# A change to a kernel

A Trainium2 kernel in raw Bass. Each change is traced through the code before it is run; then its result is given, and at the end why.

## The inputs

From the reference program:

~~~python
kernel_name = 'mk_cond_seq_d2_seqx_r2_79ede9'
~~~

The reference program's inputs, by name, type and shape:

~~~text
x: float32 [64, 128, 512]
cond_2048: float32 [64, 1024]
mask_BxSx1_fk1: float32 [64, 128, 1]
mask_BxS_ff1: float32 [64, 128]
L0_cond_ln_w: float32 [512]
L0_cond_ln_b: float32 [512]
L0_cond_Wq: float32 [512, 512]
L0_cond_bq: float32 [512]
L0_cond_Wk: float32 [512, 512]
L0_cond_bk: float32 [512]
L0_cond_Wv: float32 [512, 512]
L0_cond_bv: float32 [512]
L0_cond_W_emb: float32 [1024, 1024]
L0_cond_b_emb: float32 [1024]
L0_cond_ln2_w: float32 [512]
L0_cond_ln2_b: float32 [512]
L0_cond_W_out: float32 [512, 512]
L0_cond_b_out: float32 [512]
L1_cond_norm_w: float32 [512]
L1_cond_norm_b: float32 [512]
L1_cond_q_w: float32 [512, 512]
L1_cond_q_b: float32 [512]
L1_cond_k_w: float32 [512, 512]
L1_cond_k_b: float32 [512]
L1_cond_v_w: float32 [512, 512]
L1_cond_v_b: float32 [512]
L1_cond_emb_w: float32 [1024, 1024]
L1_cond_emb_b: float32 [1024]
L1_cond_sb_norm_w: float32 [512]
L1_cond_sb_norm_b: float32 [512]
L1_cond_out_w: float32 [512, 512]
L1_cond_out_b: float32 [512]
~~~

## The kernel

This version passes the check below. Parts that the changes do not touch are left out, as marked.

~~~python
from contextlib import ExitStack
from itertools import islice, zip_longest
import concourse.bass as bass
from concourse import mybir
F32 = mybir.dt.float32
F32R = mybir.dt.float32r
ALU = mybir.AluOpType
ACT = mybir.ActivationFunctionType
AX_X = mybir.AxisListType.X
P = 128
PAIR = 2
# ... lines 12 to 17 stand in the diff
    return pair * per + k
def f32(ap):
    return ap.bitcast(F32)
# ... lines 21 to 25 left out
def build(nc, T, out):
    x_d, cond_d = T["x"], T["cond_2048"]
    B, S, D = x_d.shape
    TE = cond_d.shape[1]
    NP = B // PAIR
    C = D // P
# ... lines 32 to 37 left out
    mask_d = nc.dram_tensor("mask_parts", [2, 2, B, S], F32).ap()
    root = ExitStack()
    with root:
        def sem(name):
            return root.enter_context(nc.semaphore(name))
        def sb(name, shape, dt=F32):
            return root.enter_context(nc.sbuf_tensor(name, shape, dt))
        ps = [root.enter_context(nc.psum_tensor(f"bank{i}", [P, 512], F32)) for i in range(8)]
        m = Tiles()
        m.w_hi = sb("w_hi", [P, 4, C, D], F32R)
        m.w_lo = sb("w_lo", [P, 4, C, D], F32R)
        m.ident = sb("ident", [P, P])
# ... lines 50 to 52 left out
        m.vec = sb("vec", [P, 64])
        m.mask_col = sb("mask_col", [P, 2, B])
        m.mask_off = sb("mask_off", [P, B])
# ... lines 56 to 58 left out
        m.eps = sb("eps", [P, 2])
        m.neg_half = sb("neg_half", [P, 2])
        m.chunk_of = sb("chunk_of", [P, 32])
        m.seen = sb("seen", [P, 1])
# ... lines 63 to 65 left out
        m.xT_hi = sb("xT_hi", [P, C, PAIR, P], F32R)
        m.xT_lo = sb("xT_lo", [P, C, PAIR, P], F32R)
# ... lines 68 to 81 left out
        m.x1 = halves(m.ends, "p (b d) -> p b d", b=PAIR)[1]
        m.v_bias_flat = sb("v_bias", [P, PAIR * D])
        m.v_bias = m.v_bias_flat[:].rearrange("p (b d) -> p b d", b=PAIR)
# ... lines 85 to 93 stand in the diff
        m.allocate = sb
# ... lines 95 to 101 stand in the diff
            vec_rows[name] = (at, n)
            at += n
        def vcol(name, c):
            r = vec_rows[name][0] + c
# ... lines 106 to 112 stand in the diff
        s1 = {n: sem("l1_" + n) for n in (
            "stats", "var", "var_eps", "rstd", "xn", "xT_ps", "xT_hi", "xT_lo", "masks", "v_bias",
            "x_biased", "qk_ps", "k", "q", "masks_in", "v_ps", "v", "s_ps", "top", "prob", "pT_ps", "pT",
            "yT_ps", "yT", "y_ps", "p_sum", "y", "y_stats", "y_var", "y_var_eps", "y_rstd", "z", "z_ps",
            "gains", "g", "tanh", "silu", "h_hi", "h_lo", "o_ps", "out", "g_last", "stored0", "stored1", "raw0", "raw1", "raw2", "raw3",
            "rows_in", "part_ps", "part", "scaled", "sum_ps", "bias", "hi", "lo_qk", "lo_vo")}
        e = [{n: sem(f"l{l}_emb_{n}") for n in ("in0", "in1", "in2", "in3", "ps", "rows", "T_ps", "scale",
                                                 "done")} for l in range(2)]
        emb_w = (T["L0_cond_W_emb"], T["L1_cond_emb_w"])
# ... lines 122 to 128 left out
        opening = first_steps(nc, m, s0, ps, T, sem, emb[0], x_d, x_in[0], mask_d, vec_rows, vcol, B, D, C, KE)
        second = layer1(nc, m, s0, s1, ps, T, emb[1], x1_d, out, x_in[1], mask_d, vec_rows, vcol, B, NP, D, C, HC,
                        H1, D1)
        layer0(nc, root, m, s0, s1, ps, T, emb[0], opening, second, x_d, x1_d, x_in[0], mask_d, B, NP, D, C, H0, D0)
def first_steps(nc, m, s, ps, T, sem, emb, x_d, x_in, mask_d, vec_rows, vcol, B, D, C, KE):
    Q, K, V, O = range(4)
    BQ, BV, BO = range(3)
# ... lines 136 to 143 stand in the diff
    mask_hi = h_flat[:, 0:2 * P].rearrange("b (l t) -> b l t", l=2)
    mask_lo = h_flat[:, 2 * P:4 * P].rearrange("b (l t) -> b l t", l=2)
    cond = m.v1[0:B, :]
    cond_tanh = m.z_flat[0:B, :]
# ... lines 148 to 155 stand in the diff
    X_BANKS = (6, 7)
# ... lines 157 to 181 stand in the diff
        for dst, src in loads:
            sp.dma_start(dst, src).then_inc(small_in, 16)
        load_rows(sp, x_d, m.xr, 0, 0, x_in)
        for n in WEIGHTS:
            sp.dma_start(raw[n], T["L0_cond_" + names[n]].rearrange("(c p) n -> p c n", p=P)).then_inc(raw_in[n], 16)
            if n == K:
                sp.dma_start(cond, T["cond_2048"]).then_inc(cond_in, 16)
        for k, name in ((BQ, "L0_cond_bq"), (BV, "L0_cond_bv"), (BO, "L0_cond_b_out")):
# ... lines 190 to 202 stand in the diff
        pool.wait_ge(made, ZEROED)
        nc.gpsimd.affine_select(out=m.ident[:], in_=m.ident[:], compare_op=ALU.not_equal, fill=1.0, base=0,
# ... lines 205 to 216 stand in the diff
        nc.gpsimd.memset(att[0:64, :, :, P:P + 1], 1.0)
        nc.gpsimd.memset(att[64:128, :, :, P + 1:P + 2], 1.0).then_inc(s["preset"], 1)
        pool.wait_ge(s["preset"], 2)
        pool.wait_ge(s["var"], 1)
        nc.gpsimd.tensor_tensor(m.ve[:], m.mv[:, :, 1], m.eps[:], ALU.add).then_inc(s["var_eps"], 1)
        pool.wait_ge(s["var_eps"], 1)
        nc.gpsimd.tensor_tensor(m.rstd[:], m.ve[:], m.neg_half[:], ALU.pow).then_inc(s["rstd"], 1)
# ... lines 224 to 229 stand in the diff
        for c in range(C):
            nc.gpsimd.tensor_tensor(m.w_lo[:, O, c, :], raw[O][:, c, :], f32(m.w_hi[:, O, c, :]),
                                    ALU.subtract).then_inc(s["out_lo"], 1)
        pool.wait_ge(s["out_lo"], C)
        yield
    def scalar(act):
        def high(n):
            act.wait_ge(raw_in[n], 16)
            if n == O:
                nc.scalar.activation(m.w_hi[:, n], raw[n], ACT.Copy).then_inc(s["split_hi"], C)
            else:
                for c in range(C):
                    nc.scalar.activation(m.w_hi[:, n, c, :], raw[n][:, c, :], ACT.Copy,
                                         scale=vcol("L0_cond_ln_w", c)).then_inc(s["split_hi"], 1)
        def part(k):
            act.wait_ge(part_ps, k + 1)
            if k == 2:
# ... lines 247 to 265 stand in the diff
            act.wait_ge(s["xT_ps"], b + 1)
            nc.scalar.activation(m.xT_hi[:, :, b, :], ps[X_BANKS[b]][:, :].rearrange("p (c t) -> p c t", c=C),
                                 ACT.Copy).then_inc(s["xT_hi"], 1)
        part(0)
# ... lines 270 to 272 left out
        part(1)
        high(V)
        high(O)
        part(2)
        act.wait_ge(cond_ps, 1)
# ... lines 278 to 284 stand in the diff
        def low(n, chunks):
            for c in chunks:
                dve.wait_ge(s["split_hi"], WEIGHTS.index(n) * C + c + 1)
                last = nc.vector.scalar_tensor_tensor(m.w_lo[:, n, c, :], raw[n][:, c, :], vcol("L0_cond_ln_w", c),
                                                      f32(m.w_hi[:, n, c, :]), ALU.mult, ALU.subtract)
# ... lines 290 to 292 left out
        dve.wait_ge(mask_ps, 1)
        nc.vector.tensor_scalar(mask_in, mask_in, -1.0, 1.0, ALU.mult, ALU.add).then_inc(mask_step, 1)
        dve.wait_ge(mask_step, 1)
        nc.vector.tensor_scalar(mask_in, mask_in, BIG, None, ALU.mult).then_inc(mask_step, 1)
        dve.wait_ge(mask_step, 2)
        nc.vector.reduce_max(mask_top, mask_in, AX_X).then_inc(mask_step, 1)
        dve.wait_ge(mask_step, 3)
        for n in range(2):
            last = nc.vector.tensor_scalar(mask_in[:, n, :], mask_in[:, n, :], mask_top[:, n:n + 1], None, ALU.subtract)
        last.then_inc(mask_step, 1)
        dve.wait_ge(mask_step, 4)
        nc.vector.tensor_copy(mask_hi, mask_in).then_inc(mask_step, 1)
        dve.wait_ge(mask_step, 5)
        nc.vector.tensor_tensor(mask_lo, mask_in, f32(mask_hi), ALU.subtract).then_inc(mask_step, 1)
# ... lines 307 to 309 left out
        dve.wait_ge(made, IDENT)
        nc.vector.reduce_sum(m.chunk_of[:], m.ident[:].rearrange("p (a r) -> p r a", a=4), AX_X)\
            .then_inc(s["key_bias"], 1)
        dve.wait_ge(s["stats"], PAIR)
        dve.wait_ge(made, CONSTS)
# ... lines 315 to 318 left out
        dve.wait_ge(vec_ready, 1)
        dve.wait_ge(s["rstd"], 1)
        for b in range(PAIR):
            nc.vector.tensor_scalar(m.xn[:, b], m.xr[:, 0, b], m.mv[:, b, 0:1], m.rstd[:, b:b + 1], ALU.subtract,
                                    ALU.mult).then_inc(s["xn"], 1)
        low(K, range(C))
        for b in range(PAIR):
# ... lines 326 to 339 stand in the diff
        yield
        for k, n in ((1, BQ), (2, BV)):
            dve.wait_ge(small_in3, 48)
            dve.wait_ge(sum_ps, k + 1)
            nc.vector.tensor_tensor(m.bias_all[:, n, :], ps[SUM_BANKS[k]][:, :], m.bias_all[:, n, :],
                                    ALU.add).then_inc((s["q_bias"], s["bias_v"])[k - 1], 1)
# ... lines 346 to 348 left out
    def tensor(pe):
        def part(k):
            n = PARTS[k]
            pe.wait_ge(raw_in[n], 16)
            for c in range(C):
                last = nc.tensor.matmul(ps[PART_BANKS[k]][32 * c:32 * c + 32, :],
                                        vcol("L0_cond_ln_b", c).broadcast_to([P, 32]), raw[n][:, c, :], start=True,
                                        stop=True, tile_position=(0, 32 * c))
# ... lines 357 to 367 stand in the diff
        pe.wait_ge(mask_step, 4)
        nc.tensor.transpose(ps[2][:, 0:B], mask_in[:, 1, :], m.ident[0:B, 0:B]).then_inc(mask_ps, 1)
        for b in range(PAIR):
            pe.wait_ge(s["xn"], b + 1)
            for c in range(C):
                last = nc.tensor.transpose(ps[X_BANKS[b]][:, c * P:(c + 1) * P], m.xn[:, b, c * P:(c + 1) * P],
                                           m.ident[:])
            last.then_inc(s["xT_ps"], 1)
        pe.wait_ge(vec_ready, 2)
# ... lines 377 to 379 left out
        pe.wait_ge(s["key_bias"], 1)
        total(0)
        yield
        pe.wait_ge(mask_off_ready, 1)
        part(1)
        yield
        total(1)
        part(2)
        pe.wait_ge(cond_step, 1)
        pe.wait_ge(s["xT_lo"], PAIR)
        for k in range(KE):
# ... lines 391 to 397 stand in the diff
        pe.wait_ge(s["q_bias"], 1)
        total(2)
        yield
        pe.wait_ge(s["bias_v"], 1)
        pe.wait_ge(cond_ready, 1)
# ... lines 403 to 408 stand in the diff
        self.nc, self.s, self.w, self.cond_T = nc, s, w, cond_T
        self.half_gain, self.half_shift, self.ident = half_gain, half_shift, ident
        self.bias, self.norm_gain, self.norm_shift = columns
        self.B, self.D, self.C, self.KE = B, D, C, KE
        self.wide = 2 * D // self.PARTS
    def room(self, parts, spare):
        B, C, D = self.B, self.C, self.D
        self.parts = [r.rearrange("p (k f) -> p k f", k=self.KE) for r in parts]
        self.rows = spare[:, 0:D]
# ... lines 418 to 423 left out
    def products(self, pe, bank):
        last = None
        for q in range(0, self.PARTS, 2):
            for t in range(2):
                pe.wait_ge(self.s[f"in{q + t}"], 16)
            at = q // 2 * self.wide
# ... lines 430 to 436 left out
    def copy_rows(self, dve, bank):
        dve.wait_ge(self.s["ps"], 1)
        self.nc.vector.tensor_copy(self.rows, bank[:, :]).then_inc(self.s["rows"], 1)
    def turned(self, pe, bank):
        pe.wait_ge(self.s["rows"], 1)
# ... lines 442 to 444 left out
    def leave_bank(self, dve, bank):
        nc, B, C = self.nc, self.B, self.C
        dve.wait_ge(self.s["T_ps"], 1)
        for c in range(C):
            at = (c % 2) * P + (c // 2) * B
# ... lines 450 to 453 left out
    def gains(self, dve):
        nc, C = self.nc, self.C
# ... lines 456 to 463 left out
        nc.vector.tensor_scalar(self.half_shift, self.shift, 0.5, None, ALU.mult).then_inc(self.s["done"], 1)
# ... lines 465 to 469 left out
def project_features(nc, w_hi, w_lo, m, f, a_hi, a_lo, dst, C, first, last=True):
    fs = slice(f * P, (f + 1) * P)
    for c in range(C):
        yield nc.tensor.matmul(dst, w_hi[:, m, c, fs], a_hi[:, c], start=(first and c == 0), stop=False)
        yield nc.tensor.matmul(dst, w_hi[:, m, c, fs], a_lo[:, c], start=False, stop=False)
        yield nc.tensor.matmul(dst, w_lo[:, m, c, fs], a_hi[:, c], start=False, stop=(last and c == C - 1))
def turn_halves(nc, ident, banks, blocks):
    half = P // 2
    for n, src in enumerate(blocks):
        for r in range(2):
            rows = slice(half * r, half * r + half)
# ... lines 481 to 483 left out
def run(steps):
    last = None
    for last in steps:
        pass
    return last
# ... lines 489 to 494 left out
def bodies(eng, NP, body, before=None):
# ... lines 496 to 506 left out
def layer0(nc, ctx, m, s, s1, ps, T, emb, opening, second, x_d, x1_d, x_in, mask_d, B, NP, D, C, H, DH):
    Q, K, V, O = range(4)
    BQ, BV, BO = range(3)
    HB = 2
    DV = DH + 1
    DY = P + HB
    HALF = P // 2
    A_BANKS, O_BANKS, Y_BANKS = (6, 2), (4, 0), ((5, 1), (6, 7))
    X_BANKS, KEY_BANKS, QUERY_BANKS = (2, 3), (6, 7), (0, 1)
    w_hi, w_lo, ident, bias_all, mask_col, xr = m.w_hi, m.w_lo, m.ident, m.bias_all, m.mask_col, m.xr
    half_gain, half_shift, eps, neg_half, seen = m.half_gain, m.half_shift, m.eps, m.neg_half, m.seen
    xn, xT_hi, xT_lo, stats, mv, ve, rstd = m.xn, m.xT_hi, m.xT_lo, m.stats, m.mv, m.ve, m.rstd
    z, g, th, hs, h_hi, h_lo, x1, v_bias, mask_now = m.z, m.g, m.th, m.hs, m.h_hi, m.h_lo, m.x1, m.v_bias, m.mask_now
    def sb(name, shape):
        return ctx.enter_context(nc.sbuf_tensor(name, shape, F32))
    n = PAIR * D
    k_exp = m.heads[:, 0:n].rearrange("p (c b t) -> p c b t", c=C, b=PAIR)
    q_exp = m.heads[:, n:2 * n].rearrange("p (b d) -> p b d", b=PAIR)
    qT = m.heads[:, 2 * n:3 * n].rearrange("p (b c t) -> p b c t", b=PAIR, c=C)
    k_rows = m.heads[:, 3 * n:4 * n].rearrange("p (b c t) -> p b c t", b=PAIR, c=C)
# ... lines 527 to 534 stand in the diff
    q_sum = sb("q_sum", [P, PAIR, H])
    stats_y = sb("stats_y", [P, PAIR, 6])
    mv_y = sb("mv_y", [P, PAIR, 2])
# ... lines 538 to 541 left out
    LAST_O_BANKS = (5, 7)
    block = ctx.enter_context(nc.Block())
    @block.sync
# ... lines 545 to 555 stand in the diff
                sp.dma_start(x1_d[prev * PAIR + b], x1[:, b]).then_inc(stored, 16)
        def body(i, first, more, last):
            if not first:
# ... lines 559 to 568 stand in the diff
                sp.wait_ge(emb.s["ps"], 1)
                for n, name in enumerate(("q_w", "k_w", "v_w", "out_w")):
                    sp.dma_start(m.raw[n], T["L1_cond_" + name].rearrange("(c p) n -> p c n", p=P))\
                        .then_inc(s1[f"raw{n}"], 16)
                for n, name in ((3, "v_b"), (4, "out_b")):
                    sp.dma_start(bias_all[:, n, :], T["L1_cond_" + name].rearrange("(o d) -> o d", o=1)
                                 .broadcast_to([P, D])).then_inc(s1["rows_in"], 16)
        bodies(sp, NP, body)
        next(following)
# ... lines 578 to 581 left out
    def _(pool):
        start = opening["gpsimd"](pool)
        next(start)
        following = second["gpsimd"](pool)
        def inverse_root(n, var, e, to, var_eps_sem, rstd_sem, pair):
            nc.gpsimd.tensor_tensor(e[:], var[:, :, 1], eps[:], ALU.add).then_inc(var_eps_sem, 1)
            pool.wait_ge(var_eps_sem, seq(1, pair, 1))
            nc.gpsimd.tensor_tensor(to[:], e[:], neg_half[:], ALU.pow).then_inc(rstd_sem, 1)
        def end(prev):
            pool.wait_ge(s["y_var"], seq(1, prev, 1))
            inverse_root(0, mv_y, ve_y, rstd_y, s["y_var_eps"], s["y_rstd"], prev)
# ... lines 593 to 598 stand in the diff
        def low_parts(prev):
            for b in range(PAIR):
                pool.wait_ge(s["h_hi"], seq(PAIR, prev, b + 1))
                nc.gpsimd.tensor_tensor(h_lo[:, :, b, :], hs[:, b], f32(h_hi[:, :, b, :]),
                                        ALU.subtract).then_inc(s["h_lo"], 1)
        def residual(pair, slot):
            pool.wait_ge(s["xn"], seq(PAIR, pair, PAIR))
            for b in range(PAIR):
                last = nc.gpsimd.tensor_tensor(xr[:, slot, b], xr[:, slot, b], bias_all[:, BO, :], ALU.add)
            last.then_inc(s["x_biased"], 1)
        def value_bias(pair, first):
# ... lines 610 to 613 left out
            nc.gpsimd.tensor_copy(mask_now[:], mask_col[:, 0, bass.ds(pair * PAIR, PAIR)]).then_inc(s["masks"], 1)
            pool.wait_ge(s["masks"], seq(1, pair, 1))
            for b in range(PAIR):
                last = nc.gpsimd.tensor_tensor(v_bias[:, b], bias_all[:, BV, :],
                                               mask_now[:, b:b + 1].broadcast_to([P, D]), ALU.mult)
            last.then_inc(s["v_bias"], 1)
# ... lines 620 to 625 stand in the diff
                next(following)
            if first:
                residual(0, 0)
# ... lines 629 to 631 left out
            if not last:
                residual(i + 1, (i + 1) % RING)
# ... lines 634 to 644 left out
    def _(dve):
# ... lines 646 to 648 left out
        following = second["vector"](dve)
        def row_stats(pair, slot):
            dve.wait_ge(x_in, seq(16, pair, 16))
            for b in range(PAIR):
                nc.vector.bn_stats(stats[:, b], xr[:, slot, b]).then_inc(s["stats"], 1)
# ... lines 654 to 663 left out
        def x_low(pair):
            for r in range(2):
                rows = slice(HALF * r, HALF * r + HALF)
                dve.wait_ge(s["xT_hi"], seq(2, pair, r + 1))
                nc.vector.tensor_tensor(xT_lo[:, :, :, rows],
                                        ps[X_BANKS[r]][:, :].rearrange("p (c b t) -> p c b t", c=C, b=PAIR),
                                        f32(xT_hi[:, :, :, rows]), ALU.subtract).then_inc(s["xT_lo"], 1)
# ... lines 671 to 675 left out
        def end_silus(prev):
            for b in range(PAIR):
                dve.wait_ge(s["tanh"], seq(PAIR, prev, b + 1))
                nc.vector.scalar_tensor_tensor(hs[:, b], th[:, b], 1.0, g[:, b], ALU.add,
                                               ALU.mult).then_inc(s["silu"], 1)
        def end_add(prev, slot, b, bank):
            if isinstance(prev, int) and prev > 0 and b == 0:
                dve.wait_ge(stored, seq(16 * PAIR, prev - 1, 16 * PAIR))
            dve.wait_ge(s["o_ps"], seq(PAIR, prev, b + 1))
            dve.wait_ge(s["x_biased"], seq(1, prev, 1))
# ... lines 686 to 695 stand in the diff
            nc.vector.tensor_tensor(q_exp[:, b], ps[2 + b][:, :], bias_all[:, BQ, :], ALU.add).then_inc(s["q"], 1)
            dve.wait_ge(s["q"], seq(PAIR, i, b + 1))
            nc.vector.reduce_max(q_max[:, b], q3, AX_X).then_inc(s["q_max"], 1)
            dve.wait_ge(s["q_max"], seq(PAIR, i, b + 1))
            nc.vector.tensor_tensor(q3, q3, q_max[:, b].unsqueeze(2).broadcast_to([P, H, DH]),
                                    ALU.subtract).then_inc(s["q_less"], 1)
        def values(i, b):
            dve.wait_ge(s["v_bias"], seq(1, i, 1))
            dve.wait_ge(s["v_ps"], seq(PAIR, i, b + 1))
            nc.vector.scalar_tensor_tensor(v[:, b, :, 0:DH], ps[4 + b][:, :].rearrange("p (h d) -> p h d", h=H),
                                           mask_now[:, b:b + 1], v_bias[:, b].rearrange("p (h d) -> p h d", h=H),
                                           ALU.mult, ALU.add).then_inc(s["v"], 1)
# ... lines 708 to 713 left out
        def weights_of(i):
            for b in range(PAIR):
# ... lines 716 to 719 left out
                for r in range(2):
                    rows = slice(DH * r, DH * r + DH)
# ... lines 722 to 803 left out
    def _(act):
        def x_high(pair):
            act.wait_ge(s["xT_ps"], seq(PAIR, pair, PAIR))
            for r in range(2):
                nc.scalar.activation(xT_hi[:, :, :, HALF * r:HALF * r + HALF],
                                     ps[X_BANKS[r]][:, :].rearrange("p (c b t) -> p c b t", c=C, b=PAIR),
                                     ACT.Copy).then_inc(s["xT_hi"], 1)
        def key_exps(i):
            for j in range(2):
# ... lines 813 to 820 stand in the diff
            act.wait_ge(s["q_less"], seq(PAIR, i, b + 1))
            nc.scalar.activation(q_exp[:, b], q_exp[:, b], ACT.Exp).then_inc(s["q_exp"], 1)
        def gates(prev, some):
            act.wait_ge(s["gains"], seq(1, prev, 1))
            for b in some:
                act.wait_ge(s["z_ps"], seq(PAIR, prev, b + 1))
                for c in range(C):
                    last = nc.scalar.activation(g[:, b, c, :], ps[6 + b][:, c * P:(c + 1) * P], ACT.Identity,
                                                scale=gains[:, 0, c, b:b + 1], bias=gains[:, 1, c, b:b + 1])
# ... lines 830 to 834 left out
        def h_high(prev):
            for b in range(PAIR):
                act.wait_ge(s["silu"], seq(PAIR, prev, b + 1))
                nc.scalar.activation(h_hi[:, :, b, :], hs[:, b], ACT.Copy).then_inc(s["h_hi"], 1)
        def query_T(i):
            act.wait_ge(s["q_tr"], seq(1, i, 1))
            for r in range(2):
                nc.scalar.activation(qT[:, :, :, HALF * r:HALF * r + HALF],
                                     ps[QUERY_BANKS[r]][:, :].rearrange("p (b c t) -> p b c t", b=PAIR, c=C),
                                     ACT.Copy).then_inc(s["qT"], 1)
        emit(opening["scalar"](act))
        following = second["scalar"](act)
# ... lines 847 to 875 left out
    def _(pe):
# ... lines 877 to 879 left out
        following = second["tensor"](pe)
# ... lines 881 to 890 left out
        def out_rows(prev, b, bank):
            pe.wait_ge(s["h_lo"], seq(PAIR, prev, b + 1))
            done = None
            for done in project_rows(nc, w_hi, w_lo, O, h_hi, h_lo, b, ps[bank], C):
                yield
            done.then_inc(s["o_ps"], 1)
        def keys_turned():
            banks = [ps[n] for n in KEY_BANKS]
            turn_halves(nc, ident, banks, [k_exp[:, c, b, :] for b in range(PAIR) for c in range(C)])\
                .then_inc(s["k_tr"], 1)
        def queries_turned():
            banks = [ps[n] for n in QUERY_BANKS]
            turn_halves(nc, ident, banks, [q_exp[:, b, c * P:(c + 1) * P] for b in range(PAIR) for c in range(C)])\
                .then_inc(s["q_tr"], 1)
# ... lines 905 to 915 stand in the diff
            if first:
                keys(0)
# ... lines 918 to 927 stand in the diff
                if f == 0:
                    pe.wait_ge(emb.s["scale"], 1)
# ... lines 930 to 938 stand in the diff
                next(following)
            for b in range(PAIR):
                if b == 1 and first:
                    next(start)
                if b == 1 and not first:
                    z_transposed(i - 1)
                run(project_rows(nc, w_hi, w_lo, Q, xT_hi, xT_lo, b, ps[2 + b], C)).then_inc(s["q_ps"], 1)
            if first:
                next(start)
            run(project_rows(nc, w_hi, w_lo, V, xT_hi, xT_lo, 0, ps[4], C)).then_inc(s["v_ps"], 1)
            value_steps = project_rows(nc, w_hi, w_lo, V, xT_hi, xT_lo, 1, ps[5], C)
            run(islice(value_steps, 3 * C - 1))
            pe.wait_ge(s["k_exp"], seq(2, i, 2))
            pe.wait_ge(s["q_exp"], seq(PAIR, i, PAIR))
# ... lines 953 to 956 left out
            run(value_steps).then_inc(s["v_ps"], 1)
# ... lines 958 to 969 left out
            for b in range(PAIR):
                if b == 1 and not last:
                    pe.wait_ge(s["xT_lo"], seq(2, i + 1, 2))
                elif b == 1:
                    pe.wait_ge(s1["xT_lo"], PAIR)
                for c in range(C):
                    for r in range(2):
                        rows = slice(DH * r, DH * r + DH)
                        done = nc.tensor.matmul(ps[A_BANKS[b]][rows, c * DV:(c + 1) * DV], k_rows[:, b, c, rows],
                                                v[:, b, 2 * c + r, :], start=True, stop=True,
                                                tile_position=(0, DH * r))
                done.then_inc(s["att_ps"], 1)
# ... lines 982 to 986 left out
            for b in range(PAIR):
                banks = Y_BANKS[b]
                pe.wait_ge(s["att"], seq(PAIR, i, b + 1))
                for c in range(C):
                    done = nc.tensor.matmul(ps[banks[c // 2]][:, (c % 2) * DY:(c % 2 + 1) * DY], qT[:, b, c, :],
                                            att[:, b, c, :], start=True, stop=True)
                done.then_inc(s["y_ps"], 1)
# ... lines 994 to 1005 left out
def layer1(nc, m, s0, s, ps, T, emb, x1_d, out, x_in, mask_d, vec_rows, vcol, B, NP, D, C, HC, H, DH):
    Q, K, V, O = range(4)
    BV, BO = 3, 4
    w_hi, w_lo, ident, bias_all, mask_col, xr = m.w_hi, m.w_lo, m.ident, m.bias_all, m.mask_col, m.xr
    half_gain, half_shift, eps, neg_half, seen, qk_bias = \
        m.half_gain, m.half_shift, m.eps, m.neg_half, m.seen, m.qk_bias
    xn, xT_hi, xT_lo, stats, mv, ve, rstd = m.xn, m.xT_hi, m.xT_lo, m.stats, m.mv, m.ve, m.rstd
    z, g, th, hs, h_hi, h_lo, y_out, v_bias, mask_now = m.z, m.g, m.th, m.hs, m.h_hi, m.h_lo, m.x1, m.v_bias, m.mask_now
    one_rows, chunk_of, top, mask_rows = m.one_rows, m.chunk_of, m.top, m.mask_rows1
    def sb(name, shape):
        return m.allocate(name, shape)
# ... lines 1017 to 1042 left out
        if isinstance(pair, int) and pair in (0, LAST):
            return LAST_V_BANKS if pair else FIRST_V_BANKS
        return V_BANKS
    def sync(sp):
        def load_masks(pair):
            for a in range(HC):
                sp.dma_start(f32(mask_rows[DH * a:DH * a + 2, :]),
                             mask_d[1, :, bass.ds(pair * PAIR, PAIR)].rearrange("r b t -> r (b t)"))\
                    .then_inc(s["masks_in"], 16)
# ... lines 1052 to 1054 left out
        def body(i, first, more, last):
# ... lines 1056 to 1063 left out
            if not last:
                sp.wait_ge(s["s_ps"], seq(PAIR * C, i, PAIR * C))
                sp.wait_ge(s["masks_in"], seq(16 * HC, i, 16 * HC))
# ... lines 1067 to 1085 left out
    def gpsimd(pool):
        def end_rstd(prev, b):
            pool.wait_ge(s["y_var"], seq(PAIR, prev, b + 1))
            nc.gpsimd.tensor_tensor(ve_y[:, b:b + 1], mv_y[:, b, 1:2], eps[:, 0:1], ALU.add).then_inc(s["y_var_eps"], 1)
# ... lines 1090 to 1092 left out
        def gains_of(pair, first):
            if first:
                pool.wait_ge(emb.s["done"], 1)
# ... lines 1096 to 1098 left out
            nc.gpsimd.tensor_copy(gains[:, 1], half_shift[:, 1, :, bass.ds(pair * PAIR, PAIR)]).then_inc(s["gains"], 1)
        def norm(pair):
            pool.wait_ge(s["var"], seq(1, pair, 1))
            nc.gpsimd.tensor_tensor(ve[:], mv[:, :, 1], eps[:], ALU.add).then_inc(s["var_eps"], 1)
# ... lines 1103 to 1109 left out
        def value_bias(pair, first):
            if not first:
                pool.wait_ge(s["v"], seq(PAIR, pair - 1, PAIR))
            nc.gpsimd.tensor_copy(mask_now[:], mask_col[:, 1, bass.ds(pair * PAIR, PAIR)]).then_inc(s["masks"], 1)
# ... lines 1114 to 1118 left out
        def low(n):
            pool.wait_ge(s["hi"], (K, Q).index(n) + 1)
# ... lines 1121 to 1152 left out
    def vector(dve):
# ... lines 1154 to 1167 left out
        def x_low(pair, b, banks=X_BANKS):
# ... lines 1169 to 1171 left out
        def keys_out(pair, chunks):
            banks = qk_banks(pair, K)
            for c in chunks:
                if c % 2 == 0:
                    dve.wait_ge(s["qk_ps"], seq(C, pair, c // 2 + 1))
                at = (c % 2) * PAIR * P
                done = nc.vector.tensor_scalar(qk[:, K, c].rearrange("p b t -> p (b t)"),
# ... lines 1179 to 1182 left out
        def maxima(i, b, some):
            for a in some:
                dve.wait_ge(s["s_ps"], seq(PAIR * C, i, b * C + a + 1))
                nc.vector.tensor_reduce(top[:, b, C * a:C * a + C],
                                        ps[a][:, :].rearrange("p (c t) -> p c t", c=C), AX_X, ALU.max,
                                        negate=True).then_inc(s["top"], 1)
# ... lines 1189 to 1232 left out
        def end_add(prev, slot, b, bank=O_BANK):
# ... lines 1234 to 1351 left out
    def scalar(act):
        def x_high(pair, b, banks=X_BANKS):
# ... lines 1354 to 1356 left out
        def queries_out(pair, chunks):
            banks = qk_banks(pair, Q)
            for c in chunks:
                if c % 2 == 0:
                    act.wait_ge(s["qk_ps"], seq(C, pair, 2 + c // 2 + 1))
                at = (c % 2) * PAIR * P
                done = nc.scalar.activation(qk[:, Q, c].rearrange("p b t -> p (b t)"),
                                            ps[banks[c // 2]][:, at:at + PAIR * P], ACT.Identity,
                                            bias=qk_bias[:, Q, c:c + 1])
                if c % 2:
                    done.then_inc(s["q"], 1)
        def exps(i, b, some=range(HC), turned=False):
            for a in some:
# ... lines 1370 to 1372 left out
                for c in range(C):
                    h = C * a + c
                    last = nc.scalar.activation(prob[:, a, c, :], ps[a][:, c * P:(c + 1) * P], ACT.Exp,
                                                bias=top[:, b, h:h + 1], accum_out=total[:, b, h:h + 1])
# ... lines 1377 to 1481 left out
    def tensor(pe):
        def x_transposed(pair, b, banks=X_BANKS):
# ... lines 1484 to 1492 left out
        def out_rows(prev, b, bank=O_BANK):
            pe.wait_ge(s["h_lo"], seq(PAIR, prev, b + 1))
            done = None
# ... lines 1496 to 1498 left out
        def projected(pair, n, chunks):
            banks = qk_banks(pair, n)
            for f in chunks:
                dst = ps[banks[f // 2]][:, (f % 2) * PAIR * P:(f % 2 + 1) * PAIR * P]
                done = None
# ... lines 1504 to 1507 left out
        def value_rows(i, b):
            done = None
# ... lines 1510 to 1512 left out
        def scores(i, b):
# ... lines 1514 to 1517 left out
            for a in range(HC):
                rows = slice(DH * a, DH * a + 2)
# ... lines 1520 to 1522 left out
            for c in range(C):
                for a in range(HC):
                    rows = slice(DH * a, DH * a + DH)
# ... lines 1526 to 1529 left out
        def prob_turned(i, b, some, banks=range(HC)):
# ... lines 1531 to 1699 left out
~~~

## The check

Each version is built for the chip and then run in the instruction-level simulator with its race detector on. The run must end, and the outputs must be finite and agree with the reference within bounds. A version can fail by a data race, a semaphore race, a deadlock, NaN or inf, wrong values, a read of memory that it has not written, or a refusal by the build. The simulator fills memory that was never written with NaN and refuses most reads of bytes that still belong to an earlier tile.

## Change 1, to the kernel above

~~~diff
--- before.py
+++ after.py
@@ -12,6 +12,7 @@
 RING = 3
 BIG = -1000000.0
 EPS = 1e-5
+LEAST = -3.0e38
 def load_rows(sp, x, xr, pair, slot, arrived):
     sp.dma_start(xr[:, slot], x[bass.ds(pair * PAIR, PAIR)].rearrange("b t d -> t b d")).then_inc(arrived, 16)
 def seq(per, pair, k):
@@ -85,9 +86,9 @@
         m.mask_now = sb("mask_now", [P, PAIR])
         m.heads = sb("heads", [P, 4 * PAIR * D])
         m.pairs = sb("pairs", [P, 2 * PAIR * (D + H0)])
-        m.rows = sb("rows", [P, D + RING * PAIR * P], F32R)
+        m.key_mask = sb("key_mask", [P, PAIR, P])
+        m.key_bias = sb("key_bias_cols", [P, C])
         m.v1 = sb("v1", [P, PAIR * D])
-        m.key_row = m.v_bias_flat[0:1, 4 * P:4 * P + D]
         m.mask_rows1 = sb("mask_rows1", [P, PAIR * P], F32R)
         m.one_rows = sb("one_rows", [P, P], F32R)
         m.top = sb("top", [P, PAIR, H1])
@@ -95,7 +96,7 @@
         x_in = [sem("l0_x_in"), sem("l1_x_in")]
         vec_rows = {}
         at = 0
-        for name in ("L0_cond_ln_w", "L0_cond_ln_b", "L0_cond_ln2_w", "L0_cond_ln2_b", "L0_cond_b_emb",
+        for name in ("L0_cond_ln_w", "L0_cond_ln_b", "L0_cond_bk", "L0_cond_ln2_w", "L0_cond_ln2_b", "L0_cond_b_emb",
                      "L1_cond_norm_w", "L1_cond_norm_b", "L1_cond_sb_norm_w", "L1_cond_sb_norm_b",
                      "L1_cond_emb_b", "L1_cond_q_b", "L1_cond_k_b"):
             n = T[name].shape[0] // P
@@ -106,7 +107,7 @@
             return m.vec[:, r:r + 1]
         s0 = {n: sem("l0_" + n) for n in (
             "preset", "masks_in", "masks", "v_bias", "x_biased", "stats", "var", "var_eps", "rstd", "xn", "xT_ps",
-            "xT_hi", "xT_lo", "kT_ps", "k_neg", "k_exp", "q_ps", "q", "q_max", "q_less", "q_exp", "v_ps", "v", "q_tr",
+            "xT_hi", "xT_lo", "kT_ps", "k_max", "k_top", "k_neg", "k_exp", "q_ps", "q", "q_max", "q_less", "q_exp", "v_ps", "v", "q_tr",
             "k_tr", "qT", "k_rows", "att_ps", "k_sum", "att", "y_ps", "q_sum", "y", "y_stats", "y_var", "y_var_eps",
             "y_rstd", "z", "z_ps", "gains", "g", "tanh", "silu", "h_hi", "h_lo", "o_ps", "x1", "stored", "split_hi",
             "split_lo", "out_lo", "key_bias", "q_bias", "bias_v")}
@@ -136,8 +137,9 @@
     WEIGHTS = (K, Q, V, O)
     names = ("Wq", "Wk", "Wv", "W_out")
     n_vec = sum(n for _, n in vec_rows.values())
-    vec_in = m.v_bias_flat[0:2 * C, 0:P]
-    vec_in2 = m.v_bias_flat[0:n_vec - 2 * C, P:2 * P]
+    VEC = 3 * C
+    vec_in = m.v_bias_flat[0:VEC, 0:P]
+    vec_in2 = m.v_bias_flat[0:n_vec - VEC, P:2 * P]
     mask_in = m.v_bias_flat[0:B, 2 * P:4 * P].rearrange("b (l t) -> b l t", l=2)
     mask_top = m.mask_now[0:B, :]
     h_flat = m.h_hi[0:B].rearrange("p c b t -> p (c b t)")
@@ -148,8 +150,6 @@
     half = C * D
     raw = [t.rearrange("p (c d) -> p c d", c=C)
            for t in (m.heads[:, half:2 * half], m.heads[:, 0:half], m.gates[:], m.ends[:])]
-    key_bias = m.rows[:, 0:D]
-    mask_rows = m.rows[:, D:].rearrange("p (r f) -> p r f", r=RING)
     v_tile = m.pairs[:, 0:PAIR * (D + 8)]
     att_tile = m.pairs[:, PAIR * (D + 8):]
     att = att_tile.rearrange("p (b c d) -> p b c d", b=PAIR, c=C)
@@ -157,25 +157,25 @@
     small_in, small_in2, small_in3, cond_in = sem("small_in"), sem("small_in2"), sem("small_in3"), sem("cond_in")
     raw_in = [sem(f"raw_in0_{n}") for n in range(4)]
     made = sem("made")
-    ZEROED, IDENT, CONSTS, CLEARED, ONES = 1, 2, 3, 5, 6
+    ZEROED, IDENT, CONSTS = 1, 2, 3
     vec_ps, vec_ready = sem("vec_ps"), sem("vec_ready")
-    mask_ps, mask_step, mask_out, mask_off_ready = sem("mask_ps"), sem("mask_step"), sem("mask_out"), sem("mask_off")
+    mask_ps, mask_step, mask_off_ready = sem("mask_ps"), sem("mask_step"), sem("mask_off")
+    mask_out, parts_out = sem("mask_out"), sem("mask_parts_out")
     tanh_ready, cond_step, cond_ps, cond_ready = sem("tanh_ready"), sem("cond_step"), sem("cond_ps"), sem("cond_ready")
-    part_ps, part_out, sum_ps, key_step = sem("part_ps0"), sem("part0"), sem("sum_ps0"), sem("key_step")
+    part_ps, part_out, sum_ps = sem("part_ps0"), sem("part0"), sem("sum_ps0")
     SPOTS = (m.bias_all[:, 4, :], m.bias_all[:, 3, :], m.bias_all[:, 4, :])
     PART_BANKS, SUM_BANKS = (4, 2, 4), (5, 3, 5)
     PARTS = (K, Q, V)
     def gain(n):
         return None if n == O else lambda c: vcol("L0_cond_ln_w", c)
     loads = [(mask_in[:, 0, :], T["mask_BxSx1_fk1"].rearrange("b s o -> b (s o)")),
-             (mask_in[:, 1, :], T["mask_BxS_ff1"]),
-             (m.key_row, T["L0_cond_bk"].rearrange("(o d) -> o d", o=1))]
+             (mask_in[:, 1, :], T["mask_BxS_ff1"])]
     loads2 = []
     for name, (r, n) in vec_rows.items():
-        if r < 2 * C:
+        if r < VEC:
             loads.append((vec_in[r:r + n, :], T[name].rearrange("(c p) -> c p", p=P)))
         else:
-            loads2.append((vec_in2[r - 2 * C:r - 2 * C + n, :], T[name].rearrange("(c p) -> c p", p=P)))
+            loads2.append((vec_in2[r - VEC:r - VEC + n, :], T[name].rearrange("(c p) -> c p", p=P)))
     def row_everywhere(name):
         return T[name].rearrange("(o d) -> o d", o=1).broadcast_to([P, D])
     def sync(sp):
@@ -190,13 +190,17 @@
             sp.dma_start(m.bias_all[:, k, :], row_everywhere(name)).then_inc(small_in3, 16)
         for dst, src in loads2:
             sp.dma_start(dst, src).then_inc(small_in2, 16)
+        sp.wait_ge(mask_step, 4)
+        sp.dma_start(mask_d[0, 0], mask_in[:, 0, :]).then_inc(mask_out, 16)
         sp.wait_ge(mask_step, 6)
         for n, part in enumerate((mask_hi, mask_lo)):
-            sp.dma_start(mask_d[:, n].rearrange("l b t -> b l t"), f32(part)).then_inc(mask_out, 16)
+            sp.dma_start(mask_d[1, n], f32(part[:, 1, :])).then_inc(parts_out, 16)
+        sp.wait_ge(mask_out, 16)
+        load_key_mask(sp, m, mask_d, 0, s["masks_in"])
         sp.wait_ge(x_in, 16)
         load_rows(sp, x_d, m.xr, 1, 1, x_in)
         emb.load(sp, range(4))
-        sp.wait_ge(mask_out, 32)
+        sp.wait_ge(parts_out, 32)
         yield
     def gpsimd(pool):
         nc.gpsimd.memset(m.ident[:], 0.0).then_inc(made, 1)
@@ -205,12 +209,7 @@
                                 pattern=[[-1, P]], channel_multiplier=1).then_inc(made, 1)
         nc.gpsimd.memset(m.eps[:], EPS)
         nc.gpsimd.memset(m.neg_half[:], -0.5).then_inc(made, 1)
-        nc.gpsimd.memset(f32(key_bias), 0.0).then_inc(made, 1)
-        nc.gpsimd.memset(f32(mask_rows), 1.0).then_inc(made, 1)
-        pool.wait_ge(made, CLEARED)
-        nc.gpsimd.memset(f32(key_bias[64:65, :]), 1.0)
-        nc.gpsimd.memset(f32(key_bias[96:97, :]), 1.0).then_inc(made, 1)
-        pool.wait_ge(made, ONES)
+        pool.wait_ge(made, CONSTS)
         nc.gpsimd.memset(v_tile, 1.0)
         nc.gpsimd.memset(att_tile, 0.0).then_inc(s["preset"], 1)
         pool.wait_ge(s["preset"], 1)
@@ -224,6 +223,7 @@
         nc.gpsimd.memset(f32(m.one_rows[:]), 1.0).then_inc(s["preset"], 1)
         pool.wait_ge(s["preset"], 2)
         pool.wait_ge(small_in3, 48)
+        pool.wait_ge(mask_out, 16)
         yield
         pool.wait_ge(raw_in[O], 16)
         pool.wait_ge(s["split_hi"], 4 * C)
@@ -247,19 +247,12 @@
                 act.wait_ge(sum_ps, 1)
             nc.scalar.activation(SPOTS[k], ps[PART_BANKS[k]][:, :], ACT.Copy).then_inc(part_out, 1)
         act.wait_ge(vec_ps, 1)
-        nc.scalar.activation(m.vec[:, 0:2 * C], ps[4][:, 0:2 * C], ACT.Copy).then_inc(vec_ready, 1)
+        nc.scalar.activation(m.vec[:, 0:VEC], ps[4][:, 0:VEC], ACT.Copy).then_inc(vec_ready, 1)
         act.wait_ge(mask_ps, 1)
         nc.scalar.activation(m.mask_col[:], ps[5][:, 0:2 * B].rearrange("p (l b) -> p l b", l=2),
                              ACT.Copy).then_inc(vec_ready, 1)
         act.wait_ge(mask_ps, 2)
         nc.scalar.activation(m.mask_off[:], ps[2][:, 0:B], ACT.Copy).then_inc(mask_off_ready, 1)
-        act.wait_ge(mask_step, 6)
-        act.wait_ge(made, ONES)
-        for pair in range(2):
-            for n, rows in enumerate((mask_hi, mask_lo)):
-                r = 64 + 32 * n
-                act.dma_start(f32(mask_rows[r:r + 1, pair, :]).rearrange("o (b t) -> o b t", b=PAIR),
-                              f32(rows[pair * PAIR:(pair + 1) * PAIR, 0, :])).then_inc(s["masks_in"], 16)
         act.wait_ge(vec_ready, 2)
         high(K)
         for b in range(PAIR):
@@ -278,7 +271,7 @@
         nc.scalar.activation(m.cond_T[:], ps[6][:, 0:KE * B].rearrange("p (k b) -> p k b", k=KE),
                              ACT.Copy, scale=0.5).then_inc(cond_ready, 1)
         act.wait_ge(vec_ps, 2)
-        nc.scalar.activation(m.vec[:, 2 * C:n_vec], ps[7][:, 0:n_vec - 2 * C],
+        nc.scalar.activation(m.vec[:, VEC:n_vec], ps[7][:, 0:n_vec - VEC],
                              ACT.Copy).then_inc(vec_ready, 1)
         yield
     def vector(dve):
@@ -326,14 +319,10 @@
             dve.wait_ge(s["xT_hi"], b + 1)
             nc.vector.tensor_tensor(m.xT_lo[:, :, b, :], ps[X_BANKS[b]][:, :].rearrange("p (c t) -> p c t", c=C),
                                     f32(m.xT_hi[:, :, b, :]), ALU.subtract).then_inc(s["xT_lo"], 1)
-        dve.wait_ge(made, ONES)
         dve.wait_ge(sum_ps, 1)
-        nc.vector.tensor_tensor(m.key_row, ps[SUM_BANKS[0]][0:1, :], m.key_row, ALU.add).then_inc(key_step, 1)
-        dve.wait_ge(key_step, 1)
-        nc.vector.tensor_copy(key_bias[0:1, :], m.key_row).then_inc(key_step, 1)
-        dve.wait_ge(key_step, 2)
-        nc.vector.tensor_tensor(key_bias[32:33, :], m.key_row, f32(key_bias[0:1, :]),
-                                ALU.subtract).then_inc(s["key_bias"], 1)
+        r = vec_rows["L0_cond_bk"][0]
+        nc.vector.tensor_tensor(m.key_bias[:], ps[SUM_BANKS[0]][:, 0:C], m.vec[:, r:r + C],
+                                ALU.add).then_inc(s["key_bias"], 1)
         low(Q, range(C))
         dve.wait_ge(tanh_ready, 1)
         nc.vector.scalar_tensor_tensor(cond_tanh, cond_tanh, 1.0, cond, ALU.add, ALU.mult).then_inc(cond_step, 1)
@@ -357,11 +346,17 @@
             last.then_inc(part_ps, 1)
         def total(k):
             pe.wait_ge(part_out, k + 1)
+            if k == 0:
+                for f in range(C):
+                    last = nc.tensor.matmul(ps[SUM_BANKS[k]][:, f:f + 1], SPOTS[k][:, f * P:(f + 1) * P],
+                                            m.chunk_of[:, 0:1], start=True, stop=True)
+                last.then_inc(sum_ps, 1)
+                return
             nc.tensor.matmul(ps[SUM_BANKS[k]][:, :], m.chunk_of[:, 0:1].broadcast_to([P, P]), SPOTS[k], start=True,
                              stop=True).then_inc(sum_ps, 1)
         pe.wait_ge(made, IDENT)
         pe.wait_ge(small_in, 16 * len(loads))
-        nc.tensor.transpose(ps[4][:, 0:2 * C], vec_in, m.ident[0:2 * C, 0:2 * C]).then_inc(vec_ps, 1)
+        nc.tensor.transpose(ps[4][:, 0:VEC], vec_in, m.ident[0:VEC, 0:VEC]).then_inc(vec_ps, 1)
         for n in range(2):
             last = nc.tensor.transpose(ps[5][:, n * B:(n + 1) * B], mask_in[:, n, :], m.ident[0:B, 0:B])
         last.then_inc(mask_ps, 1)
@@ -391,7 +386,7 @@
             last = nc.tensor.transpose(ps[6][:, k * B:(k + 1) * B], cond_tanh[:, k * P:(k + 1) * P], m.ident[0:B, 0:B])
         last.then_inc(cond_ps, 1)
         pe.wait_ge(small_in2, 16 * len(loads2))
-        rest = n_vec - 2 * C
+        rest = n_vec - VEC
         nc.tensor.transpose(ps[7][:, 0:rest], vec_in2, m.ident[0:rest, 0:rest]).then_inc(vec_ps, 1)
         pe.wait_ge(s["split_lo"], 2)
         yield
@@ -403,6 +398,9 @@
         pe.wait_ge(s["split_lo"], 3)
         yield
     return dict(sync=sync, gpsimd=gpsimd, scalar=scalar, vector=vector, tensor=tensor)
+def load_key_mask(sp, m, mask_d, pair, arrived):
+    sp.dma_start(m.key_mask[:], mask_d[0, 0, bass.ds(pair * PAIR, PAIR)].unsqueeze(0).broadcast_to([P, PAIR, P]))\
+        .then_inc(arrived, 16)
 class Embedding:
     PARTS = 4
     def __init__(self, nc, s, w, cond_T, half_gain, half_shift, ident, columns, B, D, C, KE):
@@ -527,8 +525,8 @@
     n = PAIR * H * DV
     v = m.pairs[:, 0:n].rearrange("p (b h d) -> p b h d", b=PAIR, h=H)
     att = m.pairs[:, n:n + PAIR * C * DY].rearrange("p (b c d) -> p b c d", b=PAIR, c=C)
-    key_bias = m.rows[:, 0:D]
-    mask_rows = m.rows[:, D:].rearrange("p (r f) -> p r f", r=RING)
+    k_max = sb("k_max", [P, C, PAIR])
+    k_top = sb("k_top", [P, C, PAIR])
     k_neg = sb("k_neg", [P, C, PAIR])
     q_max = sb("q_max", [P, PAIR, H])
     k_sum = sb("k_sum", [P, PAIR, C])
@@ -545,11 +543,6 @@
     def _(sp):
         emit(opening["sync"](sp))
         following = second["sync"](sp)
-        def load_masks(pair, slot):
-            for n, r in enumerate((64, 96)):
-                sp.dma_start(f32(mask_rows[r:r + 1, slot, :]),
-                             mask_d[0, n, bass.ds(pair * PAIR, PAIR)].rearrange("b t -> (b t)").unsqueeze(0))\
-                    .then_inc(s["masks_in"], 16)
         def store(prev):
             for b in range(PAIR):
                 sp.wait_ge(s["x1"], seq(PAIR, prev, b + 1))
@@ -559,10 +552,14 @@
                 store(i - 1)
                 sp.wait_ge(stored, seq(16 * PAIR, i - 1, 16 * PAIR))
             if more:
+                sp.wait_ge(s["k_max"], seq(2, i, 2))
                 sp.wait_ge(x_in, seq(16, i, 32))
-                sp.wait_ge(s["masks_in"], seq(32, i, 64))
                 load_rows(sp, x_d, xr, i + 2, (i + 2) % RING, x_in)
-                load_masks(i + 2, (i + 2) % RING)
+                load_key_mask(sp, m, mask_d, i + 1, s["masks_in"])
+            elif not last:
+                sp.wait_ge(s["k_max"], seq(2, i, 2))
+                load_key_mask(sp, m, mask_d, i + 1, s["masks_in"])
+                next(following)
             else:
                 next(following)
             if first:
@@ -593,6 +590,17 @@
             pool.wait_ge(emb.s["done"], 1)
             nc.gpsimd.tensor_copy(gains[:, 0], half_gain[:, 0, :, bass.ds(prev * PAIR, PAIR)])
             nc.gpsimd.tensor_copy(gains[:, 1], half_shift[:, 0, :, bass.ds(prev * PAIR, PAIR)]).then_inc(s["gains"], 1)
+        def key_shift(pair):
+            if isinstance(pair, int) and pair == 0:
+                pool.wait_ge(s["key_bias"], 2)
+            for j in range(2):
+                some = slice(2 * j, 2 * j + 2)
+                bias = m.key_bias[:, some].unsqueeze(2).broadcast_to([P, 2, PAIR])
+                pool.wait_ge(s["k_max"], seq(2, pair, j + 1))
+                nc.gpsimd.tensor_tensor(k_top[:, some, :], k_max[:, some, :], bias, ALU.add).then_inc(s["k_top"], 1)
+                pool.wait_ge(s["k_top"], seq(2, pair, j + 1))
+                nc.gpsimd.tensor_tensor(k_neg[:, some, :], bias, k_top[:, some, :],
+                                        ALU.subtract).then_inc(s["k_neg"], 1)
         def norm(pair):
             pool.wait_ge(s["var"], seq(1, pair, 1))
             inverse_root(1, mv, ve, rstd, s["var_eps"], s["rstd"], pair)
@@ -620,6 +628,7 @@
         def body(i, first, more, last):
             if not first:
                 end(i - 1)
+            key_shift(i)
             if not last:
                 norm(i + 1)
             else:
@@ -686,10 +695,17 @@
             nc.vector.tensor_tensor(x1[:, b], ps[bank][:, :], xr[:, slot, b], ALU.add).then_inc(s["x1"], 1)
         def key_maxima(i):
             for j in range(2):
+                if j == 0:
+                    dve.wait_ge(s["masks_in"], seq(16, i, 16))
                 dve.wait_ge(s["kT_ps"], seq(2, i, j + 1))
-                nc.vector.tensor_reduce(k_neg[:, 2 * j:2 * j + 2, :],
-                                        ps[j][:, :].rearrange("p (c b t) -> p c b t", c=2, b=PAIR), AX_X, ALU.max,
-                                        negate=True).then_inc(s["k_neg"], 1)
+                nc.vector.tensor_copy(seen[:], eps[:, 0:1])
+                for c in (2 * j, 2 * j + 1):
+                    for b in range(PAIR):
+                        at = (c - 2 * j) * PAIR * P + b * P
+                        last = nc.vector.tensor_tensor_reduce(k_exp[:, c, b, :], ps[j][:, at:at + P],
+                                                              m.key_mask[:, b, :], 1.0, LEAST, ALU.add, ALU.max,
+                                                              accum_out=k_max[:, c, b:b + 1])
+                last.then_inc(s["k_max"], 1)
         def query_shift(i, b):
             q3 = q_exp[:, b].rearrange("p (h d) -> p h d", h=H)
             dve.wait_ge(s["q_ps"], seq(PAIR, i, b + 1))
@@ -813,8 +829,7 @@
                 act.wait_ge(s["k_neg"], seq(2, i, j + 1))
                 for c in (2 * j, 2 * j + 1):
                     for b in range(PAIR):
-                        at = (c - 2 * j) * PAIR * P + b * P
-                        last = nc.scalar.activation(k_exp[:, c, b, :], ps[j][:, at:at + P], ACT.Exp,
+                        last = nc.scalar.activation(k_exp[:, c, b, :], k_exp[:, c, b, :], ACT.Exp,
                                                     bias=k_neg[:, c, b:b + 1])
                 last.then_inc(s["k_exp"], 1)
         def query_exps(i, b):
@@ -905,11 +920,7 @@
         def body(i, first, more, last):
             def keys(f):
                 dst = ps[f // 2][:, (f % 2) * PAIR * P:(f % 2 + 1) * PAIR * P]
-                run(project_features(nc, w_hi, w_lo, K, f, xT_hi, xT_lo, dst, C, True, False))
-            def key_biases(f):
-                dst = ps[f // 2][:, (f % 2) * PAIR * P:(f % 2 + 1) * PAIR * P]
-                done = nc.tensor.matmul(dst, key_bias[:, f * P:(f + 1) * P], mask_rows[:, i % RING, :],
-                                        start=False, stop=True)
+                done = run(project_features(nc, w_hi, w_lo, K, f, xT_hi, xT_lo, dst, C, True))
                 if f % 2:
                     done.then_inc(s["kT_ps"], 1)
             pe.wait_ge(s["xT_lo"], seq(PAIR, i, PAIR))
@@ -918,10 +929,6 @@
                 next(start)
                 keys(2)
                 next(start)
-                pe.wait_ge(s["masks_in"], 64)
-                pe.wait_ge(s["key_bias"], 2)
-                key_biases(0)
-                key_biases(2)
             for f in range(C):
                 if first and f % 2 == 0:
                     continue
@@ -930,9 +937,6 @@
                 if f == 2 and not first:
                     pe.wait_ge(s["y"], seq(PAIR, i - 1, 1))
                 keys(f)
-                if f == 0:
-                    pe.wait_ge(s["masks_in"], seq(32, i, 32))
-                key_biases(f)
             if first:
                 next(start)
             elif isinstance(i, int):
~~~

### Trace

1. Hunks in order.
- `LEAST` is added.
- `m.rows` and `m.key_row` go. `m.key_mask` [128,2,128] and `m.key_bias` [128,4] arrive.
- `L0_cond_bk` joins `vec_rows`. Semaphores `k_max` and `k_top` are added.
- `VEC = 3*C` resizes `vec_in` and enters the bound of `vec_in2`. The `made` constants shrink to 3, `parts_out` is new, and `key_step` goes.
- Sync writes `mask_d[0,0]` in fp32 and the layer 1 parts, then loads the key mask.
- Pool drops the `rows` memsets and gains a `mask_out` wait. ACT drops its mask DMAs and two waits.
- DVE forms `key_bias` in columns. PE `total(0)` becomes four matmuls into bank 5.
- The layer 0 loop gets `load_key_mask`, `key_shift`, a fused add and max into `k_exp`, and an in-place exp. `key_biases` goes.

2. Space. `rows` was 512 + 3\*2\*128 = 1280 words, or 5120 B. The additions are 1024 + 16 + 32 + 32 B. Usage falls.

3. Vector columns. With C = 4: ln_w 0..3, ln_b 4..7, bk 8..11, so VEC = 12. If each embedding bias spans 8 rows, n_vec is 20+8+16+8+8 = 60, within the 64 columns of `m.vec`. `vec_in2` then has 48 rows in columns P:2P, clear of `mask_in` at 2P:4P. `loads` has 2+3 = 5 entries, and PE waits `16 * len(loads)`, so the count follows the list.

4. Is the bias total right? `chunk_of[:,0]` is 1 on partitions 0, 32, 64, 96, one row of each replicated part. `matmul(ps[5][:, f:f+1], SPOTS[0][:, f*P:(f+1)*P], chunk_of[:,0:1])` has K=128, M=128, N=1 and gives feature f\*128+m on partition m. Each start clears only the bank's bits, not data, and nothing accumulates later. Bank 5's mask columns were read before `vec_ready` 2, which PE waits for. ACT rewrites the spot in `part(2)` only after `sum_ps` 1, carried by the last matmul. DVE waited `vec_ready` 1 before reading `m.vec[:, 8:12]`. One PSUM input and one SBUF input are legal.

5. Mask through DRAM. DVE's step 4 finalises `mask_in`; sync waits it, writes, waits `mask_out` 16, and only then loads the broadcast. A source may repeat. Layer 1 still reads `mask_d[1, n]`, written from `part[:,1,:]` and covered by `parts_out` 32.

6. Does Pool overwrite `mask_in` through `v_bias` while steps 5 and 6 still read it? `mask_out` shows step 4 only. Pool's opening also waits `s["var"]` 1. The visible DVE order puts `bn` statistics use, after `dve.wait_ge(s["stats"], PAIR)`, behind mask steps 1 to 6. The instruction raising `var` is left out, but the opening's wait on it precedes the yield, so those reads are done.

7. Does ACT lose needed order with `mask_step` 6 gone? Its `h_hi` writes come through `silu`, long after DVE's mask work. The sync DMA reading `h_hi` is now `parts_out`. Sync still waits it before every load in the layer 0 bodies, and the key mask of pair 1 adds one more such path.

8. `k_exp` is `heads[:, 0:1024]`, inside raw[Q] = `heads[:, 0:2048]`. DVE now writes it at pair 0, earlier than ACT did. Readers of raw[Q] are ACT `high(Q)`, DVE `low(Q)` and PE `part(1)`. `low(Q)` waits `split_hi` for Q and runs earlier on DVE. `part(1)` is issued by a `next(start)` before `keys(1)`, which raises `kT_ps`; the Trainium skill's TensorE page says matmuls complete in program order. PE has also waited `split_lo` 1 by then. The overwrite is ordered.

9. For a middle pair i, `kT_ps` follows PE's transposes of `k_exp` from i-1, which waited `k_exp` 2i. That in turn implies ACT waited `k_neg` and Pool had read `k_max`. So the DVE write to `k_exp` and `k_max`, and Pool's writes to `k_top` and `k_neg`, are all behind their old readers. The RAW inside Pool is closed by `wait_ge(s["k_top"], 2i+j+1)`.

10. ACT reads `k_exp` after `k_neg` 2i+j+1, which follows `k_max` 2i+j+1 from the last of four DVE reductions. Banks 0 and 1 are refilled by `queries_turned`, after PE's wait on `k_exp` 2i+2, hence after DVE read them.

11. `key_mask` counts. The opening gives 16, and DVE waits 16i+16. In body i sync waits `k_max` 2i+2, then loads pair i+1, so one DMA is in flight and no read is overtaken. At i = NP-2 the `elif` loads NP-1 and calls `next(following)`; at NP-1 only `next`. The number of `next` calls is unchanged.

12. Values. Stored is k + mask, and the exp bias is bias − (k_max + bias), about −k_max. The key bias cancels in the softmax over time. The mask had its row maximum removed, so a fully masked row keeps 0. `LEAST` is a finite fp32 value below every entry.

13. Deadlock? Pool: `end(i-1)`, `key_shift(i)`, then `norm(i+1)`. `k_max` 2i+2 needs `kT_ps` 2i+2, which needs `y` of i-1 and no `rstd` of i+1. A cycle would arise, for instance, if DVE waited `rstd` of i+1 before `key_maxima(i)`. DVE's body order is left out. On pair 0 the PE waits (`cond_step`, `xT_lo`, `split_lo`) come from DVE, not from later Pool work.

14. The `seen` copy reads `eps`, already waited through CONSTS. Whether another engine writes `seen` is not printed. Remaining users of `m.rows` or `ONES` on left-out lines cannot be checked; none is printed.

15. Weighing. No fault follows from printed lines. The riskiest new access is DVE's write to `k_exp` over raw[Q], closed by `dve.wait_ge(s["kT_ps"], seq(2, i, j + 1))` with PE order and `low(Q)`. The remaining risk is the unseen DVE order around `key_shift`. The forecast is a pass.

Verdict before the run: it passes the check (chance of passing: 77 in 100).

### Result

The version failed with a data race.

~~~text
RaceCondition: Single-core race (core 0)
WRITE(seen) without proper synchronization with prior op WRITE(seen) which is DVE instruction #28, but this WRITE is only synchronized with DVE instructions through #21.
Prior Instruction I-733 : DVE TensorCopy wait:S[l0_kT_ps]>=1 out=[dt.float32@seen_set:[[1, 128], [1, 1]]] in=[dt.float32@eps_set:[[2, 128], [1, 1]]] 
Current Instruction I-739 : DVE TensorCopy wait:S[l0_kT_ps]>=2 out=[dt.float32@seen_set:[[1, 128], [1, 1]]] in=[dt.float32@eps_set:[[2, 128], [1, 1]]] 
~~~

## Trying a fix

The message sets two DVE copies into `seen` against each other: I-733, waiting `l0_kT_ps` >= 1, is the prior write and DVE instruction #28; I-739, waiting >= 2, is ordered only through #21. These are the j = 0 and j = 1 turns of `nc.vector.tensor_copy(seen[:], eps[:, 0:1])`, which change 1 added to `key_maxima`. The PE matmuls that raise `kT_ps` to 2 wait for nothing that follows the first copy, and DVE program order alone does not order two writes of the same bytes. A repair can separate the two destinations or order the copies. A two-column tile, one column per turn, adds no wait and leaves left-out users of `seen` alone. A column's next write follows through `k_max`, `k_neg`, `k_exp`, PE and the next pair's `kT_ps`.

~~~diff
--- before.py
+++ after.py
@@ -528,4 +528,5 @@
     k_max = sb("k_max", [P, C, PAIR])
     k_top = sb("k_top", [P, C, PAIR])
+    k_seen = sb("k_seen", [P, 2])
     k_neg = sb("k_neg", [P, C, PAIR])
     q_max = sb("q_max", [P, PAIR, H])
@@ -699,5 +700,5 @@
                     dve.wait_ge(s["masks_in"], seq(16, i, 16))
                 dve.wait_ge(s["kT_ps"], seq(2, i, j + 1))
-                nc.vector.tensor_copy(seen[:], eps[:, 0:1])
+                nc.vector.tensor_copy(k_seen[:, j:j + 1], eps[:, 0:1])
                 for c in (2 * j, 2 * j + 1):
                     for b in range(PAIR):
~~~

The two turns of one pair now write different words, and the same column is rewritten only after the next pair's `kT_ps`, which follows `k_exp` of the earlier pair and so its copies. The new tile holds 8 bytes per partition, well under what removing `rows` freed. No count or semaphore changes. What remains is a second fault hidden behind this one, in the left-out DVE order or in the loop's new waits; a pass is more likely. Chance of passing: 73 in 100.

The patched version passed the check.

The run confirms that giving each trip its own column removes the conflict, and that no second fault showed behind it; the patched version was not run on a chip. The patch cures the overlap without an added wait and keeps the whole change, for 8 bytes per partition. Any other users of `seen` stand on left-out lines, and the patch does not touch them.

## Why change 1 failed

The rule comes from the message: two writes of the same bytes on DVE need a synchronisation path, and queue order alone did not count. Before the change no such pair stood in `key_maxima`: each trip held one `tensor_reduce` into its own slice of `k_neg`.

On a chip the race is likely harmless. Both copies store the same `eps` value, so either order leaves the same bytes. That rests on the code; not run on a chip.

The trace in hindsight. The forecast was wrong. Step 14 stopped short: "The `seen` copy reads `eps`, already waited through CONSTS. Whether another engine writes `seen` is not printed." It checked the source and left other engines open, but never set the copy against itself one trip later.

The printed code was enough. The destination `seen[:]` has no `j` in it, the copy stands inside `for j in range(2)`, and the wait nearest before it, on `kT_ps`, comes from PE. Step 15's "No fault follows from printed lines" is therefore false.

Step 9 covered pair to pair reuse of `k_exp`, `k_max`, `k_top` and `k_neg`, and left `seen` out. Step 10 traced `k_max` outwards to ACT but did not ask whether it returns to DVE between trips.

Steps 8 and 15 also name the wrong buffer. With `Q, K, V, O = range(4)`, the `raw` list puts raw[Q] at `heads[:, half:2 * half]` and raw[K] at `heads[:, 0:half]`, so `k_exp` lies over raw[K]. Its readers are ACT `high(K)`, DVE `low(K)` and PE `part(0)`, not the ones that step 8 lists. This did not cause the failure.

To carry over. When a change puts a scratch or marker write inside a loop, compare its destination across consecutive trips on the same engine. If the bytes repeat on DVE, find a wait (direct or through other engines) or an explicit drain ahead of the later write that covers the earlier one, or give each trip bytes of its own, because this checker does not accept DVE queue order for two writes of the same bytes.
